# Self- and cross-attention, GELU MLP and top-2 mixture of experts

A Trainium2 kernel in Tile, and a series of changes to it. Each change is traced through the code, then its result is given.

The checked input has 8192 rows of 128 values, so `NT` is 64, and `x_all` and `h_all` each keep 32 KiB per partition in `const` for the whole kernel. Up to three `sequence` generators interleave attention: TensorE multiplies and transposes into PSUM, ScalarE takes exponentials against a row maximum from VectorE, and GpSimd spreads heads and copies the corner weights. The attention pools `wk`, `wp`, `wtp` and `kx` close before `late` opens. Chunks of four row tiles then pass through the MLP, the gate and the nine experts, eight routed and one shared. The framework places the pools and orders every access to a tile by its recorded readers and writers.

## The inputs

The reference program's inputs, by name, type and shape:

~~~text
L0_attn_hidden_states: float32 [32, 256, 128]
L0_attn_encoder_hidden_states: float32 [1, 256, 128]
L0_attn_scorer_logits: float32 [1, 256]
L0_attn_ln1_g: float32 [128]
L0_attn_ln1_b: float32 [128]
L0_attn_c_attn_w: float32 [128, 384]
L0_attn_c_attn_b: float32 [384]
L0_attn_attn_proj_w: float32 [128, 128]
L0_attn_attn_proj_b: float32 [128]
L0_attn_lnx_g: float32 [128]
L0_attn_lnx_b: float32 [128]
L0_attn_q_attn_w: float32 [128, 128]
L0_attn_q_attn_b: float32 [128]
L0_attn_x_kv_w: float32 [128, 256]
L0_attn_x_kv_b: float32 [256]
L0_attn_x_proj_w: float32 [128, 128]
L0_attn_x_proj_b: float32 [128]
L0_attn_ln2_g: float32 [128]
L0_attn_ln2_b: float32 [128]
L0_attn_fc_w: float32 [128, 512]
L0_attn_fc_b: float32 [512]
L0_attn_mlp_proj_w: float32 [512, 128]
L0_attn_mlp_proj_b: float32 [128]
L0_ffn_gate_w: float32 [128, 8]
L0_ffn_gate_b: float32 [8]
L0_ffn_sw1: float32 [1, 128, 256]
L0_ffn_sb1: float32 [1, 256]
L0_ffn_sw2: float32 [1, 128, 128]
L0_ffn_sb2: float32 [1, 128]
L0_ffn_rw1: float32 [8, 128, 256]
L0_ffn_rb1: float32 [8, 256]
L0_ffn_rw2: float32 [8, 128, 128]
L0_ffn_rb2: float32 [8, 128]
~~~

## The kernel

This version passes the check below.

~~~python
from contextlib import ExitStack
import concourse.bass as bass
import concourse.tile as tile
from concourse import mybir
from concourse._compat import with_exitstack
from concourse.masks import make_identity
F32 = mybir.dt.float32
BF16 = mybir.dt.bfloat16
AF = mybir.ActivationFunctionType
ALU = mybir.AluOpType
AX = mybir.AxisListType
PSUM = bass.MemoryType.PSUM
P = 128
D = 128
S = 256
NH = 16
HD = 8
NG = 4
NJ = 4
FF = 512
NE = 8
EPS = 1e-5
SCALE = HD ** -0.5
NEG = -1e30
IN_FLIGHT = 3
COLS = ["ln1_g", "ln1_b", "lnx_g", "lnx_b", "ln2_g", "ln2_b", "bq", "bk", "bqx", "bkx"]
C_FC = len(COLS)
C_B1 = C_FC + FF // P
NCOL = C_B1 + 2 * (NE + 1)
R_BV, R_BO, R_BVX, R_BOX, R_BM, R_SC = 0, D, 2 * D, 3 * D, 4 * D, 5 * D
R_GB = R_SC + S
NROW = R_GB + NE
@with_exitstack
def transformer_moe_kernel(ctx: ExitStack, tc: tile.TileContext, ins, out: bass.AP):
    nc = tc.nc
    x_in = ins["x"]
    NT = x_in.shape[0] // P
    NB = NT // 2
    const = ctx.enter_context(tc.tile_pool(name="const", bufs=1))
    x_all = const.tile([P, NT, D], F32, name="x_all")
    h_all = const.tile([P, NT, D], F32, name="h_all")
    xv = x_in.rearrange("(n p) d -> p n d", p=P)
    nc.sync.dma_start(out=x_all[:, 0:4, :], in_=xv[:, 0:4, :])
    cols = const.tile([P, NCOL], F32, name="cols")
    nc.scalar.dma_start(out=cols, in_=ins["cols"])
    rows = const.tile([P, NROW], F32, name="rows")
    nc.scalar.dma_start(out=rows, in_=ins["rows"].partition_broadcast(P))
    def weight(name, shape, src, eng):
        t = const.tile(shape, F32, name=name)
        eng.dma_start(out=t, in_=src)
        return t
    wqkv = weight("wqkv", [P, 3 * D], ins["c_attn_w"], nc.sync)
    wkvx = weight("wkvx", [P, 2 * D], ins["x_kv_w"], nc.scalar)
    enc = weight("enc", [P, 2, D], ins["enc"].rearrange("(n p) d -> p n d", p=P), nc.scalar)
    wo = weight("wo", [P, D], ins["attn_proj_w"], nc.sync)
    wqx = weight("wqx", [P, D], ins["q_attn_w"], nc.scalar)
    wox = weight("wox", [P, D], ins["x_proj_w"], nc.sync)
    for i in range(4, NT, 8):
        j = min(i + 8, NT)
        nc.sync.dma_start(out=x_all[:, i:j, :], in_=xv[:, i:j, :])
    wfc = weight("wfc", [P, FF], ins["fc_w"], nc.scalar)
    wmlp = weight("wmlp", [P, FF // P, D], ins["mlp_proj_w"].rearrange("(c p) d -> p c d", p=P), nc.scalar)
    wgate = weight("wgate", [P, NE], ins["gate_w"], nc.scalar)
    def col(i):
        return cols[:, i : i + 1]
    c_of = {n: col(i) for i, n in enumerate(COLS)}
    def row(at, n):
        return rows[:, at : at + n]
    ident = const.tile([P, P], F32, name="ident")
    make_identity(nc, ident)
    ident_b = const.tile([P, P], BF16, name="ident_b")
    make_identity(nc, ident_b)
    nhalf = const.tile([P, 4], F32, name="nhalf")
    nc.gpsimd.memset(nhalf, -0.5)
    def mask(name, reps, n, base):
        t = const.tile([P, reps, n], BF16, name=name)
        nc.gpsimd.memset(t, 0.0)
        nc.gpsimd.affine_select(
            out=t, in_=t, compare_op=ALU.is_ge, fill=NEG, base=base,
            pattern=[[0, reps], [-1, n]], channel_multiplier=1,
        )
        return t
    m_self = mask("m_self", NJ, P, 0)
    m_cross0 = mask("m_cross0", 2, P + 2, 2)
    m_cross1 = mask("m_cross1", 2, S, P + 2)
    m_corner = mask("m_corner", 2, 2, 2 - P)
    id_cross = const.tile([P, P], BF16, name="id_cross")
    make_identity(nc, id_cross)
    one_row = const.tile([1, 3, P], BF16, name="one_row")
    nc.gpsimd.memset(one_row, 1.0)
    nc.sync.dma_start(out=id_cross[P - 3 : P, :], in_=one_row)
    parts = const.tile([1, 3, 2, S], BF16, name="parts")
    left = const.tile([1, S], F32, name="left")
    nc.vector.tensor_scalar(left, rows[0:1, R_SC : R_SC + S], -3e38, None, ALU.max)
    for i in range(3):
        nc.vector.tensor_copy(parts[:, i, 0, :], left)
        nc.vector.tensor_copy(parts[:, i, 1, :], left)
        if i < 2:
            nc.vector.tensor_tensor(left, left, parts[:, i, 0, :], ALU.subtract)
    nc.sync.dma_start(out=m_cross0[P - 3 : P], in_=parts[:, :, :, 0 : P + 2])
    nc.sync.dma_start(out=m_cross1[P - 3 : P], in_=parts)
    head_of = const.tile([P, NH], F32, name="head_of")
    nc.gpsimd.memset(head_of, 1.0)
    nc.gpsimd.affine_select(out=head_of, in_=head_of, compare_op=ALU.is_ge, fill=0.0, base=0,
                            pattern=[[-HD, NH]], channel_multiplier=1)
    nc.gpsimd.affine_select(out=head_of, in_=head_of, compare_op=ALU.is_ge, fill=0.0, base=HD - 1,
                            pattern=[[HD, NH]], channel_multiplier=-1)
    head_j = const.tile([P, NJ], F32, name="head_j")
    nc.vector.tensor_reduce(head_j, head_of.rearrange("p (g j) -> p j g", j=NJ), AX.X, ALU.add)
    mod32 = const.tile([P, NE], F32, name="mod32")
    nc.vector.tensor_reduce(
        mod32, ident.rearrange("p (t r) -> p r t", r=32)[:, 0:NE, :], AX.X, ALU.add)
    div32 = const.tile([P, 4], F32, name="div32")
    nc.vector.tensor_reduce(div32, ident.rearrange("p (t r) -> p t r", r=32), AX.X, ALU.add)
    bqs = const.tile([P, 2], F32, name="bqs")
    nc.vector.tensor_scalar(bqs[:, 0:1], c_of["bq"], SCALE, None, ALU.mult)
    nc.vector.tensor_scalar(bqs[:, 1:2], c_of["bqx"], SCALE, None, ALU.mult)
    def moments(pool, srcs, tag):
        n = len(srcs)
        st = pool.tile([P, n, 6], F32, tag=f"st{tag}", name="st")
        mv = pool.tile([P, n, 2], F32, tag=f"mv{tag}", name="mv")
        for i, s in enumerate(srcs):
            nc.vector.bn_stats(st[:, i, :], s)
            nc.vector.bn_aggr(mv[:, i, :], st[:, i, :])
        return mv
    def rsqrt(pool, mv, mul, add, tag):
        n = mv.shape[1]
        r = pool.tile([P, n], F32, tag=f"r{tag}", name="r")
        nc.gpsimd.tensor_scalar(r, mv[:, :, 1], mul, add, ALU.mult, ALU.add)
        nc.gpsimd.tensor_tensor(r, r, nhalf[:, 0:n], ALU.pow)
        return r
    def normed(dst, src, mv, r, i):
        nc.vector.tensor_scalar(dst, src, mv[:, i, 0:1], r[:, i : i + 1], ALU.subtract, ALU.mult)
    with ExitStack() as actx:
        big = actx.enter_context(tc.tile_pool(name="big", bufs=2, space=PSUM))
        ps = actx.enter_context(tc.tile_pool(name="ps", bufs=4, space=PSUM))
        wk = actx.enter_context(tc.tile_pool(name="wk", bufs=3))
        wp = actx.enter_context(tc.tile_pool(name="wp", bufs=8))
        wtp = actx.enter_context(tc.tile_pool(name="wtp", bufs=4))
        kx = actx.enter_context(tc.tile_pool(name="kx", bufs=1))
        def bank(name):
            return ps.tile([P, 512], F32, tag="ps", name=name)
        def transposed(srcs, g, b, dst):
            pt = bank("pt_x")
            for i, s in enumerate(srcs):
                nc.tensor.transpose(pt[:, i * P : (i + 1) * P], s, ident)
            n = len(srcs) * P
            if g is None:
                nc.scalar.copy(dst, pt[:, 0:n])
            else:
                nc.scalar.activation(dst, pt[:, 0:n], AF.Identity, bias=b, scale=g)
        def projected(w, xT, bias, scale, dst):
            pq = bank("pq")
            nc.tensor.matmul(pq[:, 0:S], lhsT=w, rhs=xT, start=True, stop=True)
            nc.scalar.activation(dst, pq[:, 0:S], AF.Identity, bias=bias, scale=scale)
        def spread(dst, src, which):
            nc.gpsimd.tensor_tensor(
                dst,
                src.unsqueeze(1).to_broadcast([P, 4, S]),
                which.unsqueeze(2).to_broadcast([P, 4, S]),
                ALU.mult,
            )
        def values(w, xT, bias_at, dst):
            pv = bank("pv")
            for t in range(2):
                nc.tensor.matmul(pv[:, t * D : (t + 1) * D], lhsT=xT[:, t * P : (t + 1) * P], rhs=w,
                                 start=True, stop=True)
            for t in range(2):
                nc.vector.tensor_tensor(
                    dst[:, t, :, 0:HD],
                    pv[:, t * D : (t + 1) * D].rearrange("p (h d) -> p h d", d=HD),
                    row(bias_at, D).rearrange("p (h d) -> p h d", d=HD),
                    ALU.add,
                )
        v_pads = []
        for i in range(IN_FLIGHT + 1):
            t = kx.tile([P, 2, NH, 32], F32, name=f"vpad{i}")
            nc.gpsimd.memset(t, 0.0)
            nc.gpsimd.memset(t[:, :, :, HD : HD + 1], 1.0)
            v_pads.append(t)
        v_cross = v_pads.pop()
        c_pads = []
        for i in range(2):
            t = kx.tile([P, P], F32, name=f"cpad{i}")
            nc.gpsimd.memset(t, 0.0)
            c_pads.append(t)
        encT = kx.tile([P, S], F32, name="encT")
        transposed([enc[:, 0, :], enc[:, 1, :]], None, None, encT)
        ktx = kx.tile([P, S], F32, name="ktx")
        projected(wkvx[:, 0:D], encT, c_of["bkx"], 1.0, ktx)
        kmx = kx.tile([P, NJ, S], F32, name="kmx")
        spread(kmx, ktx, head_j)
        values(wkvx[:, D : 2 * D], encT, R_BVX, v_cross)
        v_corner = kx.tile([P, NG, NJ, 32], F32, name="v_corner")
        nc.gpsimd.memset(v_corner, 0.0)
        for h in range(NH):
            nc.sync.dma_start(out=v_corner[2 * h : 2 * h + 2, h // NJ, h % NJ, 0 : HD + 1],
                              in_=v_cross[0:2, 1, h, 0 : HD + 1])
        turns = {"copy": 0, "corner": 0}
        def moved(dst, src):
            turns["copy"] += 1
            if turns["copy"] % 5 in (0, 2):
                nc.scalar.copy(dst, src)
            else:
                nc.vector.tensor_copy(dst, src)
        def weights(qg, km, qb, cross):
            qs = slice(qb * P, qb * P + P)
            nk = S if qb else (P + 2 if cross else P)
            per = NJ if nk == P else 2
            sc = None
            ws = []
            for g in range(NG):
                if per == 2 or g % 2 == 0:
                    sc = big.tile([P, 2, 512], F32, tag="big", name="sc")
                banks = range(2) if per == 2 else range(g % 2, g % 2 + 1)
                for n, i in enumerate(banks):
                    t = sc[:, i, 0 : per * nk]
                    nc.tensor.matmul(t, lhsT=qg[:, g, qs], rhs=km[:, per * n : per * n + per, 0:nk],
                                     start=True, stop=False)
                    tk = t.rearrange("p (c k) -> p c k", k=nk)
                    if not cross:
                        nc.tensor.matmul(tk[:, :, nk - P : nk], lhsT=ident_b, rhs=m_self[:, 0:per, :],
                                         start=False, stop=True)
                    elif qb:
                        nc.tensor.matmul(t, lhsT=id_cross, rhs=m_cross1, start=False, stop=True)
                    else:
                        nc.tensor.matmul(t, lhsT=id_cross, rhs=m_cross0, start=False, stop=False)
                        nc.tensor.matmul(tk[:, :, P : P + 2], lhsT=ident_b, rhs=m_corner, start=False, stop=True)
                s4 = sc[:, banks[0] : banks[-1] + 1, 0 : per * nk].rearrange("p a (c k) -> p a c k", k=nk)
                m = wk.tile([P, NJ], F32, tag="m", name="m", bufs=6)
                nc.vector.tensor_reduce(m.rearrange("p (a c) -> p a c", c=per), s4, AX.X, ALU.max, negate=True)
                w = wp.tile([P, NJ, S], F32, tag="w", name="w")
                for j in range(NJ):
                    nc.scalar.activation(w[:, j, 0:nk], s4[:, j // per, j % per, :], AF.Exp, bias=m[:, j : j + 1])
                ws.append(w)
            return ws
        def weighted(ws, vp, qb, cross):
            av = bank("av").rearrange("p (g q) -> p g q", g=NG)
            corner = cross and not qb
            pc = None
            if corner:
                turns["corner"] += 1
                cp = c_pads[turns["corner"] % 2]
                for g in range(NG):
                    nc.gpsimd.tensor_copy(
                        cp[:, 8 * g : 8 * g + 8].rearrange("p (j k) -> p j k", k=2), ws[g][:, :, P : P + 2])
                pt = bank("pt_c")
                nc.tensor.transpose(pt[:, 0:P], cp, ident)
                pc = wk.tile([P, P], F32, tag="pc", name="pc")
                nc.vector.tensor_copy(pc, pt[:, 0:P])
            for g in range(NG):
                wts = []
                for kb in range(qb + 1):
                    pt = bank("pt_w")
                    for j in range(NJ):
                        nc.tensor.transpose(pt[:, j * P : (j + 1) * P], ws[g][:, j, kb * P : (kb + 1) * P], ident)
                    wt = wtp.tile([P, NJ, P], F32, tag="wt", name="wt")
                    moved(wt.rearrange("p j q -> p (j q)"), pt)
                    wts.append(wt)
                for kb, wt in enumerate(wts):
                    for j in range(NJ):
                        nc.tensor.matmul(
                            av[32 * j : 32 * j + 32, g, :], lhsT=vp[:, kb, NJ * g + j, :], rhs=wt[:, j, :],
                            start=kb == 0, stop=kb == qb and not corner)
                if corner:
                    nc.tensor.matmul(av[:, g, :], lhsT=v_corner[:, g].rearrange("p j r -> p (j r)"), rhs=pc,
                                     start=False, stop=True)
            avs = wk.tile([P, NG, P], F32, tag="avs", name="avs")
            moved(avs, av)
            return avs
        def merged(avs, w, res, dst):
            pa = bank("pa").rearrange("p (g r) -> p g r", g=NG)
            for g in range(NG):
                nc.tensor.transpose(pa[:, g, :], avs[:, g, :], ident)
            pah = pa.rearrange("p g (j r) -> p (g j) r", r=32)
            rec = wk.tile([P, NH], F32, tag="rec", name="rec")
            nc.vector.reciprocal(rec, pah[:, :, HD])
            a = wk.tile([P, NH, HD], F32, tag="a", name="a")
            nc.vector.tensor_tensor(a, pah[:, :, 0:HD], rec.unsqueeze(2).to_broadcast([P, NH, HD]), ALU.mult)
            pt = bank("pt_a")
            nc.tensor.transpose(pt[:, 0:P], a.rearrange("p h d -> p (h d)"), ident)
            aT = wk.tile([P, P], F32, tag="aT", name="aT")
            nc.scalar.copy(aT, pt[:, 0:P])
            po = bank("po")
            nc.tensor.matmul(po[:, 0:D], lhsT=aT, rhs=w, start=True, stop=True)
            nc.vector.tensor_tensor(dst, po[:, 0:D], res, ALU.add)
        def sequence(b):
            xs = [x_all[:, 2 * b + t, :] for t in range(2)]
            hs = [h_all[:, 2 * b + t, :] for t in range(2)]
            mv = moments(wk, xs, "a")
            r1 = rsqrt(wk, mv, 1.0, EPS, "a")
            r2 = rsqrt(wk, mv, 1.0 + EPS, EPS * EPS, "b")
            xn = wk.tile([P, 2, D], F32, tag="xn", name="xn")
            res = wk.tile([P, 2, D], F32, tag="res", name="res")
            for t in range(2):
                normed(hs[t], xs[t], mv, r1, t)
                normed(xn[:, t, :], xs[t], mv, r2, t)
                nc.gpsimd.tensor_tensor(res[:, t, :], hs[t], row(R_BO, D), ALU.add)
            xT = wk.tile([P, S], F32, tag="xT", name="xT")
            transposed([xn[:, 0, :], xn[:, 1, :]], c_of["ln1_g"], c_of["ln1_b"], xT)
            qt = wk.tile([P, S], F32, tag="qt", name="qt")
            projected(wqkv[:, 0:D], xT, bqs[:, 0:1], SCALE, qt)
            kt = wk.tile([P, S], F32, tag="kt", name="kt")
            projected(wqkv[:, D : 2 * D], xT, c_of["bk"], 1.0, kt)
            km = wk.tile([P, NJ, S], F32, tag="km", name="km")
            spread(km, kt, head_j)
            qg = wk.tile([P, NG, S], F32, tag="qg", name="qg")
            spread(qg, qt, div32)
            vp = v_pads[b % len(v_pads)]
            values(wqkv[:, 2 * D : 3 * D], xT, R_BV, vp)
            yield
            for qb in range(2):
                ws = weights(qg, km, qb, False)
                yield
                avs = weighted(ws, vp, qb, False)
                yield
                merged(avs, wo, res[:, qb, :], hs[qb])
            mv = moments(wk, hs, "a")
            r = rsqrt(wk, mv, 1.0, EPS, "a")
            xn = wk.tile([P, 2, D], F32, tag="xn", name="xn")
            res = wk.tile([P, 2, D], F32, tag="res", name="res")
            for t in range(2):
                normed(xn[:, t, :], hs[t], mv, r, t)
                nc.gpsimd.tensor_tensor(res[:, t, :], hs[t], row(R_BOX, D), ALU.add)
            xT = wk.tile([P, S], F32, tag="xT", name="xT")
            transposed([xn[:, 0, :], xn[:, 1, :]], c_of["lnx_g"], c_of["lnx_b"], xT)
            qt = wk.tile([P, S], F32, tag="qt", name="qt")
            projected(wqx, xT, bqs[:, 1:2], SCALE, qt)
            qg = wk.tile([P, NG, S], F32, tag="qg", name="qg")
            spread(qg, qt, div32)
            yield
            for qb in range(2):
                ws = weights(qg, kmx, qb, True)
                yield
                avs = weighted(ws, v_cross, qb, True)
                yield
                merged(avs, wox, res[:, qb, :], hs[qb])
        running, b, turn = [], 0, 0
        while b < NB or running:
            if b < NB and len(running) < IN_FLIGHT and turn % 4 == 0:
                running.append(sequence(b))
                b += 1
            turn += 1
            running = [s for s in running if next(s, "end") != "end"]
    late = ctx.enter_context(tc.tile_pool(name="late", bufs=1))
    w1 = late.tile([P, NE + 1, 2 * D], F32, name="w1")
    w2 = late.tile([P, NE + 1, D], F32, name="w2")
    nc.sync.dma_start(out=w1[:, 0:NE, :], in_=ins["rw1"].rearrange("e d f -> d e f"))
    nc.sync.dma_start(out=w1[:, NE, :], in_=ins["sw1"])
    nc.sync.dma_start(out=w2[:, 0:NE, :], in_=ins["rw2"].rearrange("e f d -> f e d"))
    nc.sync.dma_start(out=w2[:, NE, :], in_=ins["sw2"])
    xnT = h_all.rearrange("p n d -> p (n d)")
    lg = late.tile([P, NT, NE], F32, name="lg")
    CH = 4
    NCH = NT // CH
    with ExitStack() as mctx:
        pst = mctx.enter_context(tc.tile_pool(name="pst", bufs=2, space=PSUM))
        psf = mctx.enter_context(tc.tile_pool(name="psf", bufs=3, space=PSUM))
        pso = mctx.enter_context(tc.tile_pool(name="pso", bufs=2, space=PSUM))
        psg = mctx.enter_context(tc.tile_pool(name="psg", bufs=1, space=PSUM))
        wk = mctx.enter_context(tc.tile_pool(name="wkm", bufs=3))
        gp_ = mctx.enter_context(tc.tile_pool(name="gelu", bufs=2))
        def mlp(c):
            tiles = range(c * CH, c * CH + CH)
            hs = [h_all[:, t, :] for t in tiles]
            mv = moments(wk, hs, "a")
            r = rsqrt(wk, mv, 1.0, EPS, "a")
            xn = wk.tile([P, CH, D], F32, tag="xn", name="xn")
            res = wk.tile([P, CH, D], F32, tag="res", name="res")
            pt = pst.tile([P, 512], F32, tag="pt", name="pt")
            for i in range(CH):
                normed(xn[:, i, :], hs[i], mv, r, i)
                nc.gpsimd.tensor_tensor(res[:, i, :], hs[i], row(R_BM, D), ALU.add)
                nc.tensor.transpose(pt[:, i * P : (i + 1) * P], xn[:, i, :], ident)
            xT = wk.tile([P, CH * P], F32, tag="xT", name="xT")
            nc.vector.tensor_scalar(xT, pt, c_of["ln2_g"], c_of["ln2_b"], ALU.mult, ALU.add)
            g = gp_.tile([P, FF // P, CH * P], F32, tag="g", name="g")
            for f in range(FF // P):
                pf = psf.tile([P, 512], F32, tag="pf", name="pf")
                nc.tensor.matmul(pf, lhsT=wfc[:, f * P : (f + 1) * P], rhs=xT, start=True, stop=True)
                nc.scalar.activation(g[:, f, :], pf, AF.Gelu_apprx_tanh, bias=col(C_FC + f))
            yield
            po = pso.tile([P, CH, D], F32, tag="po", name="po")
            h3 = wk.tile([P, CH, D], F32, tag="h3", name="h3")
            for i in range(CH):
                for f in range(FF // P):
                    nc.tensor.matmul(po[:, i, :], lhsT=g[:, f, i * P : (i + 1) * P], rhs=wmlp[:, f, :],
                                     start=f == 0, stop=f == FF // P - 1)
            nc.vector.tensor_tensor(h3, po, res, ALU.add)
            mv = moments(wk, [h3[:, i, :] for i in range(CH)], "b")
            r = rsqrt(wk, mv, 1.0, EPS, "b")
            xs = [x_all[:, t, :] for t in tiles]
            for i in range(CH):
                normed(h3[:, i, :], h3[:, i, :], mv, r, i)
                nc.gpsimd.tensor_tensor(xs[i], xs[i], h3[:, i, :], ALU.add)
            yield
            mv = moments(wk, xs, "c")
            r = rsqrt(wk, mv, 1.0, EPS, "c")
            xm = wk.tile([P, CH, D], F32, tag="xm", name="xm")
            pt = pst.tile([P, 512], F32, tag="pt", name="pt")
            for i in range(CH):
                normed(xm[:, i, :], xs[i], mv, r, i)
                nc.tensor.transpose(pt[:, i * P : (i + 1) * P], xm[:, i, :], ident)
            nc.scalar.copy(xnT[:, c * CH * P : (c + 1) * CH * P], pt)
            pg = psg.tile([P, CH, NE], F32, tag="pg", name="pg")
            for i, t in enumerate(tiles):
                nc.tensor.matmul(pg[:, i, :], lhsT=xnT[:, t * P : (t + 1) * P], rhs=wgate, start=True, stop=True)
            nc.vector.tensor_tensor(
                lg[:, c * CH : (c + 1) * CH, :], pg,
                row(R_GB, NE).unsqueeze(1).to_broadcast([P, CH, NE]), ALU.add)
        running, c = [], 0
        while c < NCH or running:
            if c < NCH:
                running.append(mlp(c))
                c += 1
            running = [s for s in running if next(s, "end") != "end"]
    moe = ctx.enter_context(tc.tile_pool(name="moe", bufs=1))
    def bc(a):
        return a.unsqueeze(2).to_broadcast([P, NT, NE])
    def big_t(name):
        return moe.tile([P, NT, NE], F32, name=name)
    def small_t(name):
        return moe.tile([P, NT], F32, name=name)
    rank = moe.tile([P, NE], F32, name="rank")
    for e in range(NE):
        nc.gpsimd.memset(rank[:, e : e + 1], float(NE - e))
    rank_b = rank.unsqueeze(1).to_broadcast([P, NT, NE])
    cwp = moe.tile([P, NT, 32], F32, name="cwp")
    nc.gpsimd.memset(cwp, 0.0)
    nc.gpsimd.memset(cwp[:, :, NE : NE + 1], 1.0)
    def first_of(src, mx, name):
        at = big_t(f"at{name}")
        nc.vector.tensor_tensor(at, src, bc(mx), ALU.is_equal)
        nc.vector.tensor_tensor(at, at, rank_b, ALU.mult)
        top = small_t(f"top{name}")
        nc.vector.tensor_reduce(top, at, AX.X, ALU.max)
        one = big_t(f"one{name}")
        nc.vector.tensor_tensor(one, at, bc(top), ALU.is_equal)
        return one
    mx1 = small_t("mx1")
    nc.vector.tensor_reduce(mx1, lg, AX.X, ALU.max)
    pr = big_t("pr")
    nc.vector.tensor_tensor(pr, lg, bc(mx1), ALU.subtract)
    nc.scalar.activation(pr, pr, AF.Exp)
    den = small_t("den")
    nc.vector.tensor_reduce(den, pr, AX.X, ALU.add)
    nc.vector.reciprocal(den, den)
    nc.vector.tensor_tensor(pr, pr, bc(den), ALU.mult)
    one1 = first_of(lg, mx1, "1")
    rest = big_t("rest")
    nc.vector.scalar_tensor_tensor(rest, one1, NEG, lg, ALU.mult, ALU.add)
    mx2 = small_t("mx2")
    nc.vector.tensor_reduce(mx2, rest, AX.X, ALU.max)
    one2 = first_of(rest, mx2, "2")
    nc.vector.tensor_tensor(one1, one1, one2, ALU.add)
    nc.vector.tensor_tensor(cwp[:, :, 0:NE], pr, one1, ALU.mult)
    sel = moe.tile([P, NE, P], F32, name="sel")
    nc.vector.tensor_copy(sel, mod32.unsqueeze(2).to_broadcast([P, NE, P]))
    bias2 = moe.tile([P, D], F32, name="bias2")
    nc.gpsimd.memset(bias2, 0.0)
    for t in range(4):
        nc.sync.dma_start(out=bias2[32 * t : 32 * t + NE, :], in_=ins["rb2"])
        nc.sync.dma_start(out=bias2[32 * t + NE : 32 * t + NE + 1, :], in_=ins["sb2"])
    pa_ = ctx.enter_context(tc.tile_pool(name="pa_", bufs=2, space=PSUM))
    pb_ = ctx.enter_context(tc.tile_pool(name="pb_", bufs=2, space=PSUM))
    pc_ = ctx.enter_context(tc.tile_pool(name="pc_", bufs=2, space=PSUM))
    po_ = ctx.enter_context(tc.tile_pool(name="po_", bufs=2, space=PSUM))
    hp = ctx.enter_context(tc.tile_pool(name="hp", bufs=2))
    wk = ctx.enter_context(tc.tile_pool(name="wke", bufs=3))
    ov = out.rearrange("(n p) d -> p n d", p=P)
    def experts(c):
        rhs = xnT[:, c * CH * P : (c + 1) * CH * P]
        pw = pc_.tile([P, 512], F32, tag="pc", name="pw")
        nc.tensor.transpose(pw[:, 0:P], cwp[:, c * CH : (c + 1) * CH, :].rearrange("p t r -> p (t r)"), ident)
        cwd = wk.tile([P, CH, P], F32, tag="cwd", name="cwd")
        nc.vector.tensor_tensor(
            cwd, pw[:, 0:P].unsqueeze(1).to_broadcast([P, CH, P]),
            div32.unsqueeze(2).to_broadcast([P, CH, P]), ALU.mult)
        h = hp.tile([P, NE + 1, CH * P], F32, tag="h", name="h")
        for e in range(NE + 1):
            pa = pa_.tile([P, 512], F32, tag="pa", name="pa")
            pb = pb_.tile([P, 512], F32, tag="pb", name="pb")
            nc.tensor.matmul(pa, lhsT=w1[:, e, 0:D], rhs=rhs, start=True, stop=True)
            nc.tensor.matmul(pb, lhsT=w1[:, e, D : 2 * D], rhs=rhs, start=True, stop=True)
            sa = wk.tile([P, CH * P], F32, tag="sa", name="sa")
            nc.scalar.activation(sa, pa, AF.Silu, bias=col(C_B1 + 2 * e))
            nc.vector.scalar_tensor_tensor(h[:, e, :], pb, col(C_B1 + 2 * e + 1), sa, ALU.add, ALU.mult)
            if e < NE:
                pc = pc_.tile([P, 512], F32, tag="pc", name="pc")
                nc.tensor.matmul(pc, lhsT=sel[:, e, :], rhs=cwd.rearrange("p t q -> p (t q)"),
                                 start=True, stop=True)
                nc.vector.tensor_tensor(h[:, e, :], h[:, e, :], pc, ALU.mult)
        yield
        po = po_.tile([P, CH, D], F32, tag="po", name="po")
        for i in range(CH):
            for e in range(NE + 1):
                nc.tensor.matmul(po[:, i, :], lhsT=h[:, e, i * P : (i + 1) * P], rhs=w2[:, e, :],
                                 start=e == 0, stop=False)
            nc.tensor.matmul(po[:, i, :], lhsT=cwd[:, i, :], rhs=bias2, start=False, stop=True)
        mv = moments(wk, [po[:, i, :] for i in range(CH)], "d")
        r = rsqrt(wk, mv, 1.0, EPS, "d")
        y = wk.tile([P, CH, D], F32, tag="y", name="y")
        for i in range(CH):
            normed(y[:, i, :], po[:, i, :], mv, r, i)
        nc.gpsimd.tensor_tensor(y, y, x_all[:, c * CH : (c + 1) * CH, :], ALU.add)
        nc.sync.dma_start(out=ov[:, c * CH : (c + 1) * CH, :], in_=y)
    running, c = [], 0
    while c < NCH or running:
        if c < NCH:
            running.append(experts(c))
            c += 1
        running = [s for s in running if next(s, "end") != "end"]
def kernel(**inputs):
    import numpy as np
    import concourse.bacc as bacc
    from concourse.bass_utils import run_bass_kernel_spmd
    a = {k.replace("L0_attn_", "").replace("L0_ffn_", ""): np.asarray(v) for k, v in inputs.items()}
    shape = a["hidden_states"].shape
    def halves(b):
        return [b[..., i : i + P].reshape(-1, P) for i in range(0, b.shape[-1], P)]
    qkv_b, kvx_b = halves(a["c_attn_b"]), halves(a["x_kv_b"])
    named = {n: a[n].reshape(1, P) for n in COLS if n in a}
    named |= {"bq": qkv_b[0], "bk": qkv_b[1], "bqx": a["q_attn_b"].reshape(1, P), "bkx": kvx_b[0]}
    packed = [named[n] for n in COLS] + halves(a["fc_b"])
    b1 = np.concatenate([a["rb1"], a["sb1"]])
    packed.append(b1.reshape(2 * (NE + 1), P))
    rows = [qkv_b[2], a["attn_proj_b"], kvx_b[1], a["x_proj_b"], a["mlp_proj_b"], a["scorer_logits"], a["gate_b"]]
    given = {
        "x": a["hidden_states"].reshape(-1, D),
        "enc": a["encoder_hidden_states"].reshape(-1, D),
        "cols": np.concatenate(packed).T,
        "rows": np.concatenate([r.reshape(-1) for r in rows]),
        "sw1": a["sw1"][0],
        "sw2": a["sw2"][0],
        "sb2": a["sb2"],
    }
    for n in ("c_attn_w", "attn_proj_w", "q_attn_w", "x_kv_w", "x_proj_w", "fc_w", "mlp_proj_w", "gate_w",
              "rw1", "rw2", "rb2"):
        given[n] = a[n]
    nc = bacc.Bacc("TRN2", target_bir_lowering=False, num_devices=1)
    arrays, ins = {}, {}
    for name, v in given.items():
        v = np.ascontiguousarray(v)
        arrays[f"in_{name}_dram"] = v
        ins[name] = nc.dram_tensor(f"in_{name}_dram", v.shape, mybir.dt.from_np(v.dtype), kind="ExternalInput").ap()
    o = nc.dram_tensor("out_dram", given["x"].shape, F32, kind="ExternalOutput").ap()
    with tile.TileContext(nc) as tc:
        transformer_moe_kernel(tc, ins, o)
    r = run_bass_kernel_spmd(nc, [arrays], core_ids=[0])
    return r.results[0]["out_dram"].reshape(shape)
~~~

## The check

Each version is built for the chip and then run in the instruction-level simulator with its race detector on. The run must end, and the outputs must be finite and agree with the reference within bounds. A version can fail by a data race (a PSUM bank conflict among them), a semaphore race, a deadlock, NaN or inf, wrong values, a read of memory that it has not written, or a refusal by the build. The simulator fills memory that was never written with NaN and refuses most reads of bytes that still belong to an earlier tile. Tile gives a tile its slot at its first write; tiles of one tag take their slots in the order in which the code first writes them, while other ready work may be reordered; a deadlock over slots is found when the kernel is built.

## Change 1, to the kernel above

~~~diff
--- before.py
+++ after.py
@@ -25,7 +25,8 @@
 IN_FLIGHT = 3
 COLS = ["ln1_g", "ln1_b", "lnx_g", "lnx_b", "ln2_g", "ln2_b", "bq", "bk", "bqx", "bkx"]
 C_FC = len(COLS)
-C_B1 = C_FC + FF // P
+C_SC = C_FC + FF // P
+C_B1 = C_SC + 2
 NCOL = C_B1 + 2 * (NE + 1)
 R_BV, R_BO, R_BVX, R_BOX, R_BM, R_SC = 0, D, 2 * D, 3 * D, 4 * D, 5 * D
 R_GB = R_SC + S
@@ -61,6 +62,12 @@
     wfc = weight("wfc", [P, FF], ins["fc_w"], nc.scalar)
     wmlp = weight("wmlp", [P, FF // P, D], ins["mlp_proj_w"].rearrange("(c p) d -> p c d", p=P), nc.scalar)
     wgate = weight("wgate", [P, NE], ins["gate_w"], nc.scalar)
+    w1 = const.tile([P, NE + 1, 2 * D], F32, name="w1")
+    w2 = const.tile([P, NE + 1, D], F32, name="w2")
+    nc.sync.dma_start(out=w1[:, 0:NE, :], in_=ins["rw1"].rearrange("e d f -> d e f"))
+    nc.sync.dma_start(out=w1[:, NE, :], in_=ins["sw1"])
+    nc.sync.dma_start(out=w2[:, 0:NE, :], in_=ins["rw2"].rearrange("e f d -> f e d"))
+    nc.sync.dma_start(out=w2[:, NE, :], in_=ins["sw2"])
     def col(i):
         return cols[:, i : i + 1]
     c_of = {n: col(i) for i, n in enumerate(COLS)}
@@ -196,7 +203,7 @@
         for h in range(NH):
             nc.sync.dma_start(out=v_corner[2 * h : 2 * h + 2, h // NJ, h % NJ, 0 : HD + 1],
                               in_=v_cross[0:2, 1, h, 0 : HD + 1])
-        turns = {"copy": 0, "corner": 0}
+        turns = {"copy": 0}
         def moved(dst, src):
             turns["copy"] += 1
             if turns["copy"] % 5 in (0, 2):
@@ -206,7 +213,7 @@
         def weights(qg, km, qb, cross):
             qs = slice(qb * P, qb * P + P)
             nk = S if qb else (P + 2 if cross else P)
-            per = NJ if nk == P else 2
+            per = 512 // nk if nk < S and not cross else 2
             sc = None
             ws = []
             for g in range(NG):
@@ -239,8 +246,7 @@
             corner = cross and not qb
             pc = None
             if corner:
-                turns["corner"] += 1
-                cp = c_pads[turns["corner"] % 2]
+                cp = c_pads[turns["copy"] % 2]
                 for g in range(NG):
                     nc.gpsimd.tensor_copy(
                         cp[:, 8 * g : 8 * g + 8].rearrange("p (j k) -> p j k", k=2), ws[g][:, :, P : P + 2])
@@ -521,7 +527,7 @@
     qkv_b, kvx_b = halves(a["c_attn_b"]), halves(a["x_kv_b"])
     named = {n: a[n].reshape(1, P) for n in COLS if n in a}
     named |= {"bq": qkv_b[0], "bk": qkv_b[1], "bqx": a["q_attn_b"].reshape(1, P), "bkx": kvx_b[0]}
-    packed = [named[n] for n in COLS] + halves(a["fc_b"])
+    packed = [named[n] for n in COLS] + halves(a["fc_b"]) + halves(a["scorer_logits"])
     b1 = np.concatenate([a["rb1"], a["sb1"]])
     packed.append(b1.reshape(2 * (NE + 1), P))
     rows = [qkv_b[2], a["attn_proj_b"], kvx_b[1], a["x_proj_b"], a["mlp_proj_b"], a["scorer_logits"], a["gate_b"]]
~~~

The change loads `w1` and `w2` into `const` as well as `late`, packs `scorer_logits` into `cols` ahead of the expert biases, rewrites `per`, and picks `cp` by `turns["copy"]`. Two things are to be checked: whether `const` with the added tiles fits in SBUF beside every pool open with it, and whether `col(C_B1 + 2 * e)` addresses the expert biases in the order `packed` lays down.

`w1` holds 9 * 256 fp32, 9 KiB per partition, and `w2` holds 9 * 128, 4.5 KiB. With `NT` = 64, `x_all` and `h_all` take 64 KiB, and the remaining `const` tiles about 21.2 KiB, so `const` is about 98.7 KiB and stays open throughout. Attention adds `wk` at about 50.3 KiB (`km` and `qg` alone are 24), `wp` at 8 * 4 KiB and `wtp` at 4 * 2 KiB, which makes about 189 KiB. The Trainium skill's SBUF page leaves about 208 KiB of a partition usable, so about 19 remain. `kx` opens next: four 4 KiB `vpad` tiles, two 512-byte `cpad` tiles, `encT` and `ktx` at 1 KiB each, `kmx` at 4 and `v_corner` at 2, together 25 KiB. It cannot be placed.

`packed` lays down 10 named columns, 4 of `fc_b`, 2 of `scorer_logits` and 18 expert rows. `C_B1` is 16 and `NCOL` is 34, so `col(C_B1 + 2 * e)` is the first half of expert e's bias. That place agrees; the build stops at `kx`.

Verdict: the build refuses it.

Result: the version was refused by the build.

~~~text
ValueError: Not enough space for pool "kx" with 25 kb per partition, max_allocated=0 in MemoryType.SB. There was 18.75 kb per partition left
  Pool allocated at kernel.py:147
  line 554, in kernel: transformer_moe_kernel(tc, ins, o)
~~~

## Change 2, to the kernel above

~~~diff
--- before.py
+++ after.py
@@ -206,7 +206,7 @@
         def weights(qg, km, qb, cross):
             qs = slice(qb * P, qb * P + P)
             nk = S if qb else (P + 2 if cross else P)
-            per = NJ if nk == P else 2
+            per = 512 // nk if nk < S and not cross else 2
             sc = None
             ws = []
             for g in range(NG):
@@ -239,8 +239,7 @@
             corner = cross and not qb
             pc = None
             if corner:
-                turns["corner"] += 1
-                cp = c_pads[turns["corner"] % 2]
+                cp = c_pads[turns["copy"] % 2]
                 for g in range(NG):
                     nc.gpsimd.tensor_copy(
                         cp[:, 8 * g : 8 * g + 8].rearrange("p (j k) -> p j k", k=2), ws[g][:, :, P : P + 2])
~~~

The change computes `per` from `512 // nk` for self-attention blocks narrower than `S`, and picks `cp` from `c_pads` by the parity of `turns["copy"]`. Two things are to be checked: whether `per` gives each call of `weights` a group that fills its banks of `sc` as `s4` reads them, and whether each corner's `cp` holds only its own weights and zeros when it is transposed.

`weights` has four cases. Self-attention with `qb` 0 has `nk` = 128, so `512 // nk` gives 4. Self-attention with `qb` 1 has `nk` = 256, which fails `nk < S`, and both cross cases fail `not cross`, so each takes 2. At 4, group g writes 4 * 128 = 512 columns into bank `g % 2`, and `s4` reads that bank alone. At 2, the loop over `range(2)` writes 2 * 256 or 2 * 130 columns in each bank, and `s4` reads exactly those. Four heads come out in each case, and `j // per`, `j % per` finds each of them.

Both `c_pads` tiles are zeroed once. A corner's four copies write columns `8 * g : 8 * g + 8` for g = 0 to 3, so all 32 used columns are replaced and 32 to 127 remain zero. No `yield` stands between these copies and the transpose of `cp`, so no other sequence writes between them in code order. When parity picks one pad twice running, the framework makes the later copies wait for the earlier transpose, which reads that pad. Either pad gives the right corner.

Verdict: it passes the check.

Result: the version passed the check.

## Change 3, on top of change 2

This one passes the check and is taken as given; a later change starts from it.

~~~diff
--- before.py
+++ after.py
@@ -196,7 +196,7 @@
         for h in range(NH):
             nc.sync.dma_start(out=v_corner[2 * h : 2 * h + 2, h // NJ, h % NJ, 0 : HD + 1],
                               in_=v_cross[0:2, 1, h, 0 : HD + 1])
-        turns = {"copy": 0, "corner": 0}
+        turns = {"copy": 0}
         def moved(dst, src):
             turns["copy"] += 1
             if turns["copy"] % 5 in (0, 2):
@@ -206,7 +206,7 @@
         def weights(qg, km, qb, cross):
             qs = slice(qb * P, qb * P + P)
             nk = S if qb else (P + 2 if cross else P)
-            per = 512 // nk if nk < S and not cross else 2
+            per = NJ if nk == P else 2
             sc = None
             ws = []
             for g in range(NG):
~~~

## Change 4, on top of change 3

~~~diff
--- before.py
+++ after.py
@@ -25,7 +25,8 @@
 IN_FLIGHT = 3
 COLS = ["ln1_g", "ln1_b", "lnx_g", "lnx_b", "ln2_g", "ln2_b", "bq", "bk", "bqx", "bkx"]
 C_FC = len(COLS)
-C_B1 = C_FC + FF // P
+C_SC = C_FC + FF // P
+C_B1 = C_SC + 2
 NCOL = C_B1 + 2 * (NE + 1)
 R_BV, R_BO, R_BVX, R_BOX, R_BM, R_SC = 0, D, 2 * D, 3 * D, 4 * D, 5 * D
 R_GB = R_SC + S
@@ -61,6 +62,12 @@
     wfc = weight("wfc", [P, FF], ins["fc_w"], nc.scalar)
     wmlp = weight("wmlp", [P, FF // P, D], ins["mlp_proj_w"].rearrange("(c p) d -> p c d", p=P), nc.scalar)
     wgate = weight("wgate", [P, NE], ins["gate_w"], nc.scalar)
+    w1 = const.tile([P, NE + 1, 2 * D], F32, name="w1")
+    w2 = const.tile([P, NE + 1, D], F32, name="w2")
+    nc.sync.dma_start(out=w1[:, 0:NE, :], in_=ins["rw1"].rearrange("e d f -> d e f"))
+    nc.sync.dma_start(out=w1[:, NE, :], in_=ins["sw1"])
+    nc.sync.dma_start(out=w2[:, 0:NE, :], in_=ins["rw2"].rearrange("e f d -> f e d"))
+    nc.sync.dma_start(out=w2[:, NE, :], in_=ins["sw2"])
     def col(i):
         return cols[:, i : i + 1]
     c_of = {n: col(i) for i, n in enumerate(COLS)}
@@ -206,7 +213,7 @@
         def weights(qg, km, qb, cross):
             qs = slice(qb * P, qb * P + P)
             nk = S if qb else (P + 2 if cross else P)
-            per = NJ if nk == P else 2
+            per = 512 // nk if nk < S and not cross else 2
             sc = None
             ws = []
             for g in range(NG):
@@ -342,12 +349,6 @@
             turn += 1
             running = [s for s in running if next(s, "end") != "end"]
     late = ctx.enter_context(tc.tile_pool(name="late", bufs=1))
-    w1 = late.tile([P, NE + 1, 2 * D], F32, name="w1")
-    w2 = late.tile([P, NE + 1, D], F32, name="w2")
-    nc.sync.dma_start(out=w1[:, 0:NE, :], in_=ins["rw1"].rearrange("e d f -> d e f"))
-    nc.sync.dma_start(out=w1[:, NE, :], in_=ins["sw1"])
-    nc.sync.dma_start(out=w2[:, 0:NE, :], in_=ins["rw2"].rearrange("e f d -> f e d"))
-    nc.sync.dma_start(out=w2[:, NE, :], in_=ins["sw2"])
     xnT = h_all.rearrange("p n d -> p (n d)")
     lg = late.tile([P, NT, NE], F32, name="lg")
     CH = 4
@@ -520,7 +521,7 @@
     qkv_b, kvx_b = halves(a["c_attn_b"]), halves(a["x_kv_b"])
     named = {n: a[n].reshape(1, P) for n in COLS if n in a}
     named |= {"bq": qkv_b[0], "bk": qkv_b[1], "bqx": a["q_attn_b"].reshape(1, P), "bkx": kvx_b[0]}
-    packed = [named[n] for n in COLS] + halves(a["fc_b"])
+    packed = [named[n] for n in COLS] + halves(a["fc_b"]) + halves(a["scorer_logits"])
     b1 = np.concatenate([a["rb1"], a["sb1"]])
     packed.append(b1.reshape(2 * (NE + 1), P))
     rows = [qkv_b[2], a["attn_proj_b"], kvx_b[1], a["x_proj_b"], a["mlp_proj_b"], a["scorer_logits"], a["gate_b"]]
~~~

The change moves `w1` and `w2` with their loads from `late` to `const`, packs `scorer_logits` into `cols` before the expert biases, and computes `per` from `512 // nk`. Two things are to be checked: whether `C_FC`, `C_SC`, `C_B1` and `NCOL` agree with the order and count of columns in `packed`, and whether SBUF holds `w1` and `w2` together with the attention pools.

`C_FC` is 10 and `FF // P` is 4, so `C_SC` is 14, `C_B1` is 16 and `NCOL` is 16 + 18 = 34. `packed` holds 10 named rows, 4 halves of `fc_b`, 2 halves of the 256 scorer logits and 18 expert rows: 34 in that order. The constants agree with it, and `col(C_FC + f)` does not move.

`const` now carries `w1` (9 * 256 fp32, 9 KiB) and `w2` (9 * 128 fp32, 4.5 KiB) during attention, which in the version it starts from came only after `actx` closed. With 64 KiB of `x_all` and `h_all` and about 21.2 KiB of other tiles, `const` is about 98.7 KiB. `wk` takes about 50.3, `wp` 32 and `wtp` 8, so about 189 KiB is placed when `kx` opens. The Trainium skill gives about 208 KiB usable per partition, so about 19 remain. `kx` needs 16 KiB of value pads, 1 of `cpad` tiles, 2 for `encT` and `ktx`, 4 for `kmx` and 2 for `v_corner`: 25 KiB. The pool has no place, and the build refuses it.

Verdict: the build refuses it.

Result: the version was refused by the build.

~~~text
ValueError: Not enough space for pool "kx" with 25 kb per partition, max_allocated=0 in MemoryType.SB. There was 18.75 kb per partition left
  Pool allocated at kernel.py:147
  line 548, in kernel: transformer_moe_kernel(tc, ins, o)
~~~

## Change 5, to the kernel above

~~~diff
--- before.py
+++ after.py
@@ -61,6 +61,12 @@
     wfc = weight("wfc", [P, FF], ins["fc_w"], nc.scalar)
     wmlp = weight("wmlp", [P, FF // P, D], ins["mlp_proj_w"].rearrange("(c p) d -> p c d", p=P), nc.scalar)
     wgate = weight("wgate", [P, NE], ins["gate_w"], nc.scalar)
+    w1 = const.tile([P, NE + 1, 2 * D], F32, name="w1")
+    w2 = const.tile([P, NE + 1, D], F32, name="w2")
+    nc.sync.dma_start(out=w1[:, 0:NE, :], in_=ins["rw1"].rearrange("e d f -> d e f"))
+    nc.sync.dma_start(out=w1[:, NE, :], in_=ins["sw1"])
+    nc.sync.dma_start(out=w2[:, 0:NE, :], in_=ins["rw2"].rearrange("e f d -> f e d"))
+    nc.sync.dma_start(out=w2[:, NE, :], in_=ins["sw2"])
     def col(i):
         return cols[:, i : i + 1]
     c_of = {n: col(i) for i, n in enumerate(COLS)}
~~~

The change allocates `w1` and `w2` in `const` and loads them before attention, while the later allocations and loads in `late` stay. Two things are to be checked: whether SBUF holds the added `const` tiles beside the pools open in each phase, and whether the `w1` and `w2` that `experts` reads are tiles whose loads fill every slice used.

The SBUF pools open when `kx` is entered are `const`, `wk`, `wp` and `wtp`. `const` gains 9 KiB for `w1` and 4.5 KiB for `w2`, beside about 21.2 KiB of weights, masks and small tiles. `wk` takes about 50.3 KiB, of which three slots each of the 4 KiB `km` and `qg` are 24; `wp` takes 8 * 4 KiB and `wtp` 4 * 2 KiB. `kx` itself asks for 25 KiB: 16 for four `vpad` tiles, 4 for `kmx`, 2 for `v_corner`, 3 for the rest. These come to about 150 KiB. The Trainium skill puts usable SBUF at about 208 KiB per partition, which leaves about 58 for `x_all` and `h_all`. At `NT` = 64 they need 64. `const` and the first three pools are placed first, so `kx` finds about 19 KiB instead of 25.

The later `w1 = late.tile(...)` and `w2 = late.tile(...)` rebind both names before `experts` runs. Their loads fill slices 0 to 7 and slice 8, all that `range(NE + 1)` reads. That place holds, but the build has already stopped at `kx`.

Verdict: the build refuses it.

Result: the version was refused by the build.

~~~text
ValueError: Not enough space for pool "kx" with 25 kb per partition, max_allocated=0 in MemoryType.SB. There was 18.78125 kb per partition left
  Pool allocated at kernel.py:146
  line 554, in kernel: transformer_moe_kernel(tc, ins, o)
~~~
